# A change to a kernel

A Trainium2 kernel in raw Bass for eight cores. Each change is traced through the code before it is run; then its result is given, and at the end why.

## The inputs

From the reference program:

~~~python
kernel_name = 'mk_macaron_d1_jaxref_1024_81fb5f'
~~~

The reference program's inputs, by name, type and shape, before any split over the cores:

~~~text
L0_attn_u: float32 [8, 2048, 1024]
L0_attn_W_in: float32 [1024, 4384]
L0_attn_conv_w: float32 [2304, 4]
L0_attn_conv_b: float32 [2304]
L0_attn_dt_bias: float32 [32]
L0_attn_A_log: float32 [32]
L0_attn_norm_w: float32 [2048]
L0_attn_norm_b: float32 [2048]
L0_attn_W_out: float32 [2048, 1024]
L0_ffn_qweights: int32 [6, 1024, 1024]
L0_ffn_scales: float32 [6, 1024, 64]
L0_ffn_biases: float32 [6, 1024]
L0_ffn_lora_a: float32 [6, 32, 1024]
L0_ffn_lora_b: float32 [6, 1024, 32]
L0_ffn_ln_gamma: float32 [3, 1024]
L0_ffn_ln_beta: float32 [3, 1024]
~~~

## The kernel

This version passes the check below. Parts that the changes do not touch are left out, as marked.

~~~python
import numpy as np
import ml_dtypes
import concourse.bass as bass
import concourse.mybir as mybir
from concourse.bass_utils import run_bass_kernel_spmd
from concourse.alu_op_type import AluOpType
from contextlib import ExitStack
F32 = mybir.dt.float32
BF16 = mybir.dt.bfloat16
I32 = mybir.dt.int32
AF = mybir.ActivationFunctionType
OP = AluOpType
T = 2048
D = 1024
DI = 2048
DPROJ = 4384
# ... lines 17 to 23 stand in the diff
        "lsqm", "mu", "m2", "lvar", "lln", "lr", "nmr", "ha", "hw", "x1", "xst0", "xst1",
        "xst2", "l1mm", "l2mm", "yev", "ysq", "ystat", "yln", "yr", "ynm", "g", "res",
        "phase", "mconst", "mprep", "alx", "winc", "wi0", "wi1", "wi2", "wi3", "wi4", "wo0",
        "wo1", "xo0", "xo1", "xo2", "ost0", "ost1", "ost2", "projmm", "evac", "halo", "csil",
# ... lines 28 to 34 stand in the diff
    nc = bass.Bass("TRN2", target_bir_lowering=False)
    st = ExitStack()
    def din(name, shape, dt=F32):
        return nc.dram_tensor(name, shape, dt, kind="ExternalInput").ap()
# ... lines 39 to 53 left out
    cbias = din("cbias", [128, 18])
    dtb = din("dtb", [128, 1])
    alog = din("alog", [128, 1])
    identb = din("identb", [128, 128], BF16)
    trimask = din("trimask", [128, 128], BF16)
    mneg = din("mneg", [128, 512], BF16)
    onesbf = din("onesbf", [128, 128], BF16)
    onesf = din("onesf", [128, 128])
    i96 = din("i96", [96, 64], BF16)
    eind = din("eind", [96, 32 * 128], BF16)
    qind = din("qind", [12, 512], BF16)
    out_t = nc.dram_tensor("out", [D, T], F32, kind="ExternalOutput").ap()
    wdq = nc.dram_tensor("wdq", [6, D, D], BF16, kind="Internal").ap()
# ... lines 67 to 70 left out
    s = {n: st.enter_context(nc.semaphore(n)) for n in SEMS}
    def sb(stk, name, shape, dt=F32):
        return stk.enter_context(nc.sbuf_tensor(name, shape, dt))
    hb = sb(st, "hb", [128, 8 * T], BF16)
    onesb_sb = sb(st, "onesb_sb", [128, 128], BF16)
    bc_sb = sb(st, "bc_sb", [128, 48])
    lnw_sb = sb(st, "lnw_sb", [128, 24])
# ... lines 78 to 101 stand in the diff
        bnm = sb(fst, "bnm", [128, 3])
        evm_sb = sb(fst, "evm_sb", [128, 1])
        lbs = sb(fst, "lbs", [128, 4])
        rs = sb(fst, "rs", [128, 2])
        nwc_sb = sb(fst, "nwc_sb", [128, 16])
# ... lines 107 to 119 left out
        return (la_sb if och % 2 == 0 else lb_sb)[:]
# ... lines 121 to 138 stand in the diff
        bfm = sb(mst, "bfm", [128, 512], BF16)
        cfm = sb(mst, "cfm", [128, 2 * 512], BF16)
        btm = sb(mst, "btm", [128, 512], BF16)
        gms = sb(mst, "gms", [128, 2 * 512], BF16)
# ... lines 143 to 149 stand in the diff
        dtt = sb(mst, "dtt", [128, 128])
        dgt = sb(mst, "dgt", [128, 2 * 256])
        expa = sb(mst, "expa", [128, 3 * 512], BF16)
# ... lines 153 to 170 stand in the diff
            return [[] for _ in range(16)]
# ... lines 172 to 234 left out
    MIXORDER = mixer_order()
    UPOS = {u: i for i, u in enumerate(MIXORDER)}
    WORDER = [u for u in MIXORDER if u[0] in ("dt", "in", "z")]
    WPOS = {u: i for i, u in enumerate(WORDER)}
# ... lines 239 to 276 left out
    def hchunk(dc, t):
        return hb[:, dc * T + t * 512: dc * T + (t + 1) * 512]
    def ychunk(n, dc):
# ... lines 280 to 298 stand in the diff
            e.wait_ge(s["wb"], (0, 10, 16, 20, 48)[L])
        for dc in range(8):
            mm = e.matmul(out=bank(5), lhsT=onesb_sb[:], rhs=hchunk(dc, t),
                          start=dc == 0, stop=dc == 7)
        mm.then_inc(s["lsum"], 1)
        for dc in range(8):
            if dc % 4 == 0:
                e.wait_ge(s["xsq"], 2 * L + 1 + dc // 4)
            mm = e.matmul(out=bank(6), lhsT=onesb_sb[:], rhs=lsq[:, dc * 512:(dc + 1) * 512],
                          start=dc == 0, stop=dc == 7)
        mm.then_inc(s["lsqm"], 1)
    def pe_deq(e, k):
        w, dc = k // 8, k % 8
# ... lines 312 to 339 left out
        for dc in range(8):
# ... lines 341 to 363 left out
    def pe_linear(e, call, which, n):
# ... lines 365 to 375 left out
        for och in range(8):
# ... lines 377 to 379 left out
            for dc in range(8):
# ... lines 381 to 387 stand in the diff
            if which == 1 and call == 0 and n < 10 and och % 2 == 1:
# ... lines 389 to 404 left out
    def pe_ffn(e, call):
        if call == 0:
            e.wait_ge(s["c_small"], 16 * 8)
            e.wait_ge(s["bsp"], 4)
            for i in range(3):
# ... lines 410 to 423 stand in the diff
            return
# ... lines 425 to 427 left out
        elif kind == "in":
# ... lines 429 to 454 left out
        for dc in range(8):
# ... lines 456 to 503 left out
    def pe_xp(e, t, j):
# ... lines 505 to 507 left out
        src = xslot(t * 18 + 2 + j)
        for q in range(4):
            mm = e.transpose(out=ubank16(u)[:, q * 128:(q + 1) * 128],
                             in_=src[:, q * 128:(q + 1) * 128], identity=idb_sb[:])
        mm.then_inc(s["xpmm"], 1)
    def pe_decay(e, t, j):
        for h in (2 * j, 2 * j + 1):
            k = t * 32 + h
# ... lines 516 to 521 stand in the diff
            e.matmul(out=bank(4 + h % 2), lhsT=elhs[0:108, h * 128:(h + 1) * 128],
                     rhs=third(arhs, t)[0:108, :], start=False, stop=True).then_inc(s["emm"], 1)
    def pe_off(e, t, j):
# ... lines 525 to 527 left out
        if j == 0:
            e.wait_ge(s["sbc"], 16 * t + 16)
# ... lines 530 to 581 left out
    def pe_out(e, t, och):
# ... lines 583 to 585 left out
        for j in range(16):
# ... lines 587 to 589 left out
            if och == 0:
                e.wait_ge(s["yg"], t * 16 + j + 1)
            mm = e.matmul(out=ubank(u),
                          lhsT=wohalf(i)[:, j % 8 * 128:(j % 8 + 1) * 128],
                          rhs=yb[:, j * 512:(j + 1) * 512], start=j == 0, stop=j == 15)
            if j % 8 == 7:
# ... lines 596 to 607 stand in the diff
        pe_proj(e, ("dt", 1, 0))
# ... lines 609 to 615 left out
        for t in range(-1, 4):
# ... lines 617 to 647 left out
            if n < 4:
# ... lines 649 to 655 left out
                if n < 3:
# ... lines 657 to 667 stand in the diff
            e.tensor_copy(out=htile(L % 4, h),
                          in_=xhalf(j).rearrange("p (c t) -> p c t", c=4)).then_inc(s["xbc"], 1)
    def dve_ln_mid(e, L):
        e.wait_ge(s["lsum"], L + 1)
        e.tensor_scalar(out=mu_sb[:], in0=bank(5), scalar1=-1.0 / D, scalar2=None,
                        op0=OP.mult).then_inc(s["mu"], 1)
        e.wait_ge(s["lsqm"], L + 1)
        e.wait_ge(s["m2"], L + 1)
        e.scalar_tensor_tensor(out=v_sb[:], in0=bank(6), scalar=1.0 / D, in1=v_sb[:],
                               op0=OP.mult, op1=OP.subtract).then_inc(s["lvar"], 1)
    def dve_ln_scale(e, L, h):
        if h == 0:
            e.wait_ge(s["lr"], L + 1)
# ... lines 681 to 687 stand in the diff
    def dve_ln_shift(e, L, h):
        e.wait_ge(s["nmr"], L + 1)
        e.wait_ge(s["ha"], 2 * L + h + 1)
        a = e.tensor_tensor(out=htile(L % 4, h), in0=htile(L % 4, h),
                            in1=nmr_sb[:].unsqueeze(1).to_broadcast([128, 4, 512]), op=OP.add)
        if h == 1:
            a.then_inc(s["hw"], 1)
    def dve_ln_apply(e, L):
        for h in range(2):
            dve_ln_scale(e, L, h)
        for h in range(2):
            dve_ln_shift(e, L, h)
# ... lines 700 to 721 left out
    def dve_deq(e, k):
        w, dc = k // 8, k % 8
# ... lines 724 to 735 left out
        if even:
            e.tensor_scalar(out=nm[:], in0=rs[:, 0:1], scalar1=rs[:, 1:2], scalar2=-1.0 / D,
                            op0=OP.add, op1=OP.mult).then_inc(s["nm"], 1)
            e.wait_ge(s["nm"], (w // 2) * 8 + dc + 1)
        e.wait_ge(s["lomm"], k + 1)
        if w >= 4 and dc == 0:
            e.wait_ge(s["l1mm" if w == 4 else "l2mm"], 32)
            e.wait_ge(s["wdqst%d" % (w % 4)], 128)
# ... lines 744 to 755 stand in the diff
        e.wait_ge(s["wb"], 48)
        e.wait_ge(s["spl"], 30)
        e.tensor_copy(out=nwb.rearrange("p (j m) -> p j m", j=16),
                      in_=nwc_sb[:].unsqueeze(2).to_broadcast([128, 16, 128])
                      ).then_inc(s["nwp"], 1)
# ... lines 761 to 783 left out
    def dve_norm(e, N, h):
        e.wait_ge(s["yr"], N + 1)
        e.tensor_tensor(out=yhalf(N, h).rearrange("p (c t) -> p c t", c=4),
                        in0=yhalf(N, h).rearrange("p (c t) -> p c t", c=4),
                        in1=yr_sb[:].unsqueeze(1).to_broadcast([128, 4, 512]),
                        op=OP.mult).then_inc(s["ynm"], 1)
    def dve_res(e, call, n, och):
# ... lines 791 to 793 left out
        e.wait_ge(s["l2mm"], N * 8 + och + 1)
        e.scalar_tensor_tensor(out=hchunk(och, t), in0=bank(G % 3),
                               scalar=bc_sb[:, w * 8 + och:w * 8 + och + 1],
# ... lines 797 to 803 stand in the diff
                                   in0=htile(t, h), scalar=0.5,
                                   in1=xhalf(j).rearrange("p (c t) -> p c t", c=4),
                                   op0=OP.mult, op1=OP.add).then_inc(s["x1"], 1)
# ... lines 807 to 819 stand in the diff
        e.tensor_copy(out=bsp_sb[:, 0:48], in_=bc_sb[:]).then_inc(s["bsp"], 1)
        e.wait_ge(s["bsp"], 1)
        e.tensor_tensor(out=mu_sb[:, 0:48], in0=bc_sb[:], in1=bsp_sb[:, 0:48],
                        op=OP.subtract).then_inc(s["bsp"], 1)
        e.wait_ge(s["bsp"], 2)
        e.tensor_copy(out=bsp_sb[:, 48:96], in_=mu_sb[:, 0:48]).then_inc(s["bsp"], 1)
# ... lines 826 to 857 left out
    def dve_ffn(e, call):
        L0 = call * 8
# ... lines 860 to 872 stand in the diff
        for which, n in PHASES:
            N = call * 12 + n
# ... lines 875 to 886 stand in the diff
# ... lines 887 to 897 left out
                if call == 0 and n >= 10:
# ... lines 899 to 905 stand in the diff
                dve_ln_mid(e, n - 5)
            if n == 11:
                dve_hook(e, call, 2)
            for och in range(8):
# ... lines 910 to 920 left out
                if och == 4:
# ... lines 922 to 925 left out
                    if n < 2:
                        dve_ln_mid(e, L0 + 2 + n)
                    if call == 0 and n == 11:
# ... lines 929 to 940 stand in the diff
            e.wait_ge(s["adt"], t + 1)
            if t:
                e.wait_ge(s["expa"], t)
                e.wait_ge(s["spa"], 6 * t)
        e.tensor_tensor_scan(out=acum[:, q * 128:(q + 1) * 128], data0=onesf_sb[:],
                             data1=dta[:, q * 128:(q + 1) * 128], initial=0.0,
                             op0=OP.mult, op1=OP.add).then_inc(s["scan"], 1)
# ... lines 948 to 999 left out
    def dve_yo(e, t, j):
# ... lines 1001 to 1003 left out
        e.tensor_tensor(out=half(yos, k), in0=bank(7), in1=half(eas, k),
                        op=OP.mult).then_inc(s["yo"], 1)
    def dve_y(e, t, j):
        k = t * 16 + j
        e.wait_ge(s["ydmm"], k + 1)
        e.wait_ge(s["yo"], k + 1)
        e.tensor_tensor(out=half(yts, k), in0=bank(6), in1=half(yos, k),
                        op=OP.add).then_inc(s["ya"], 1)
        e.wait_ge(s["ya"], k + 1)
# ... lines 1013 to 1018 stand in the diff
        e.wait_ge(s["gsq"], t + 1)
        e.wait_ge(s["gm2"], t + 1)
        e.scalar_tensor_tensor(out=gvar[:], in0=ubank(("sq", t, 0)), scalar=1.0 / DI,
                               in1=gvar[:], op0=OP.mult, op1=OP.subtract).then_inc(s["gvar"], 1)
    def dve_sadd(e, t, q):
        for i in range(4):
            k = (t * 4 + q) * 4 + i
            e.wait_ge(s["stmm"], k + 1)
# ... lines 1027 to 1030 left out
    def dve_out(e, t, och):
        o = t * 8 + och
        x = xr[:, (o % 3) * 512:(o % 3) * 512 + 512]
        e.wait_ge(s["omm"], 2 * o + 2)
        e.wait_ge(s["xo%d" % (o % 3)], 16 * (o // 3 + 1))
        e.wait_ge(s["grr"], t + 1)
        e.tensor_tensor(out=ubank(("o", t, och)), in0=ubank(("o", t, och)), in1=grr[:],
                        op=OP.mult).then_inc(s["oscl"], 1)
        e.wait_ge(s["oscl"], o + 1)
        e.scalar_tensor_tensor(out=x, in0=ubank(("o", t, och)), scalar=bw_sb[:, och:och + 1],
                               in1=x, op0=OP.add, op1=OP.add).then_inc(s["oadd"], 1)
# ... lines 1042 to 1053 stand in the diff
        dve_silu(e, 0, 1)
        dve_tok(e, 0)
        dve_gmask(e, 0)
        for j in range(16):
            if j >= 1:
# ... lines 1059 to 1066 stand in the diff
            if t >= 0:
# ... lines 1068 to 1089 left out
            if n < 4:
                for kind, tt, i in loop2_units(t):
                    if kind == "st":
                        dve_sadd(e, n, i)
                    elif kind == "o":
                        dve_out(e, t, i)
# ... lines 1096 to 1108 stand in the diff
        e.wait_ge(s["mu"], L + 1)
        e.activation(out=v_sb[:], in_=mu_sb[:], func=AF.Square).then_inc(s["m2"], 1)
        e.wait_ge(s["lvar"], L + 1)
        e.activation(out=v_sb[:], in_=v_sb[:], func=AF.Ln, bias=eps_sb[:],
                     scale=1.0).then_inc(s["lln"], 1)
        e.wait_ge(s["lln"], L + 1)
        if L:
            e.wait_ge(s["hw"], L)
        e.activation(out=lr_sb[:], in_=v_sb[:], func=AF.Exp, scale=-0.5).then_inc(s["lr"], 1)
# ... lines 1118 to 1136 left out
        for dc in range(8):
# ... lines 1138 to 1148 left out
    def act_ffn(e, call):
        L0 = call * 8
        if call == 0:
            for dst, src in ((onesb_sb[:], onesbf), (sel_sb[:], seld), (bc_sb[:], biasc),
                             (lnw_sb[:], lnw3), (lnb_sb[:], lnb3), (evm_sb[:], evm),
                             (nwc_sb[:], nwc), (nbc_sb[:], nbc)):
                e.dma_start(out=dst, in_=src).then_inc(s["c_small"], 16)
            e.dma_start(out=la_f[:, 0:D], in_=lar[:, 0:D]).then_inc(s["c_la"], 16)
# ... lines 1157 to 1165 stand in the diff
                if n == 0:
                    act_ln_sq(e, L0 + 1)
# ... lines 1168 to 1183 left out
            if call == 0 and n in (9, 10):
                act_ln_r(e, n - 5)
            if call == 0 and n >= 9:
                act_wout(e, (2, 5, 7)[n - 9])
            if call == 0 and n == 10:
# ... lines 1189 to 1194 stand in the diff
                act_ln_sq(e, 6)
# ... lines 1196 to 1204 stand in the diff
        if U >= 3:
# ... lines 1206 to 1279 left out
    def act_gr(e, t):
        e.wait_ge(s["gvar"], t + 1)
        e.activation(out=gvar[:], in_=gvar[:], func=AF.Ln, bias=eps_sb[:], scale=1.0
                     ).then_inc(s["gln"], 1)
        e.wait_ge(s["gln"], t + 1)
        if t:
            e.wait_ge(s["oscl"], 8 * t)
        e.activation(out=grr[:], in_=gvar[:], func=AF.Exp, scale=-0.5).then_inc(s["grr"], 1)
    def act_sbc(e, t, q):
        for i in range(4):
            if t * 4 + q:
# ... lines 1291 to 1302 stand in the diff
        act_dt(e, 0)
        act_zsil(e, 0, 0)
# ... lines 1305 to 1310 stand in the diff
        act_dg(e, 0)
        act_bt(e, 0)
        act_dt_raw(e, 1)
# ... lines 1314 to 1322 stand in the diff
            n = t + 1
# ... lines 1324 to 1350 left out
                        act_zsil(e, n, j)
# ... lines 1352 to 1357 stand in the diff
                        act_zsil(e, n, i)
                    elif kind == "st" and i < 3:
# ... lines 1360 to 1362 left out
    def pool_wout(e, och):
        e.wait_ge(s["wocc"], och + 1)
# ... lines 1365 to 1393 stand in the diff
            e.wait_ge(s["winc"], 16 * 53)
# ... lines 1395 to 1414 left out
            e.tensor_copy(out=dsp[0:96, :], in_=dtr[0:96, :]).then_inc(s["sdp"], 1)
# ... lines 1416 to 1420 left out
            e.tensor_copy(out=dsp[32:64, :], in_=dtr[32:64, :]).then_inc(s["sdp"], 1)
            e.wait_ge(s["sdp"], 5 * t + 3)
            e.tensor_copy(out=dsp[64:96, :], in_=dtr[64:96, :]).then_inc(s["sdp"], 1)
# ... lines 1424 to 1476 left out
    def pool_sgm(e, t, q):
        for i in range(4):
            k = (4 * t + q) * 4 + i
            e.wait_ge(s["sbc"], k + 1)
            if k >= 4:
                e.wait_ge(s["sadd"], k - 3)
            d0 = (t % 2) * 256 + 128 + q * 32 + i * 8
            st = state[:, i * 512:(i + 1) * 512].rearrange("p (h v) -> p h v", h=8)
            e.tensor_tensor(out=st, in0=st,
                            in1=dgt[:, d0:d0 + 8].unsqueeze(2).to_broadcast([128, 8, 64]),
                            op=OP.mult).then_inc(s["sgm"], 1)
    def pool_xr(e, o):
# ... lines 1489 to 1500 stand in the diff
        o = t * 8 + och
        e.wait_ge(s["oadd"], o + 1)
# ... lines 1503 to 1516 stand in the diff
        for j in range(16):
# ... lines 1518 to 1544 left out
        for r in range(3):
            e.wait_ge(s["ost%d" % r], 16 * (11 if r < 2 else 10))
    def sp_x(e, call, j):
        i = j - (0, 16)[call]
        if j >= 3:
# ... lines 1550 to 1558 stand in the diff
                    in_=xdram(src, (i % 8) // 2, i % 2)).then_inc(s["xl%d" % (j % 3)], 16)
# ... lines 1560 to 1566 left out
        w, dc = k // 8, k % 8
# ... lines 1568 to 1571 left out
    def sp_w(e, w):
# ... lines 1573 to 1579 stand in the diff
            e.wait_ge(s["wb"], 48)
        if och >= 2:
            e.wait_ge(s["wocen"], och - 1)
            sp_wstore(e, och - 2)
        e.dma_start(out=wo_f(och), in_=woutp[och]).then_inc(s["wof%d" % (och % 2)], 16)
    def sp_wstore(e, och):
        e.wait_ge(s["wocen"], och + 1)
        e.dma_start(out=woutb[och], in_=wo_n(och)).then_inc(s["wost%d" % (och % 2)], 16)
    def sp_ffn(e, call):
        if call == 0:
            sp_scale(e, 0)
            sp_x(e, 0, 0)
            sp_x(e, 0, 1)
            for k in range(48):
# ... lines 1594 to 1612 stand in the diff
                            ("w", 6), ("w", 7), ("x", 15)):
                if kind == "w":
                    sp_wload(e, i)
                else:
# ... lines 1617 to 1630 stand in the diff
    def sp_wi(e, u):
# ... lines 1632 to 1637 stand in the diff
            U = u[1] * 18 + u[2]
            if U >= 3:
                e.wait_ge(s["cvmm"], U - 2)
            e.dma_start(out=dslot(U), in_=cdgb[u[2]]).then_inc(s["cdl%d" % (U % 3)], 16)
    def sp_wo(e, u):
        o = u[1] * 8 + u[2]
# ... lines 1644 to 1662 stand in the diff
    with nc.Block() as block:
# ... lines 1664 to 1672 stand in the diff
            dve_ffn(e, 0)
            stage_end(e, 1)
            dve_mixer(e)
            stage_end(e, 2)
# ... lines 1677 to 1700 left out
def host_inputs(inputs):
# ... lines 1702 to 1755 left out
    dtb = np.tile(dt_bias.reshape(32, 1), (4, 1))
    alog = np.tile(a_log.reshape(32, 1), (4, 1))
    identb = np.eye(128, dtype=ml_dtypes.bfloat16)
    tri = np.triu(np.ones((128, 128), np.float32)).astype(ml_dtypes.bfloat16)
    mneg = np.tile((np.triu(np.ones((128, 128), np.float32)) - 1.0) * 30000.0, (1, 4))
    mneg = mneg.astype(ml_dtypes.bfloat16)
    onesbf = np.ones((128, 128), dtype=ml_dtypes.bfloat16)
    onesf = np.ones((128, 128), np.float32)
    e3 = np.tile(np.eye(32, dtype=np.float32), (3, 1))
    i96 = np.concatenate([e3, -e3], axis=1).astype(ml_dtypes.bfloat16)
    eind = np.repeat(e3, 128, axis=1).astype(ml_dtypes.bfloat16)
    qind = -np.repeat(np.repeat(np.eye(4, dtype=np.float32), 3, axis=0), 128, axis=1)
    qind = qind.astype(ml_dtypes.bfloat16)
# ... lines 1769 to 1778 left out
def kernel(**inputs):
    in_maps = host_inputs(inputs)
    nc = build_program()
    res = run_bass_kernel_spmd(nc, in_maps, core_ids=list(range(8)))
    out = np.stack([np.asarray(r["out"]).T for r in res.results])
    return out.astype(np.float32)
~~~

## The check

Each version is built for the chip and then run in the instruction-level simulator with its race detector on. The run must end, and the outputs must be finite and agree with the reference within bounds. A version can fail by a data race, a semaphore race, a deadlock, NaN or inf, wrong values, a read of memory that it has not written, or a refusal by the build. The simulator fills memory that was never written with NaN and refuses most reads of bytes that still belong to an earlier tile.

## Change 1, to the kernel above

~~~diff
--- before.py
+++ after.py
@@ -17,7 +17,7 @@
 EPS = 1e-5
 NWI = 5
 NWO = 5
-NMCONST = 16 * 12
+NMCONST = 16 * 8
 SEMS = ("c_small", "c_la", "c_lb", "lab", "bsp", "bmm", "bmean", "bc", "sst", "spl", "q0",
         "q1", "q2", "q3", "scmm", "lomm", "tA", "nm", "wb", "wdqst0", "wdqst1", "wdqst2",
         "wdqst3", "wl0", "wl1", "wl2", "wl3", "xl0", "xl1", "xl2", "xbc", "xsq", "lsum",
@@ -28,7 +28,7 @@
         "dtrd", "dtx", "dtf", "adt", "scan", "expa", "sdp", "spa", "elhs", "tokmm", "dg",
         "dtt", "btmm", "btc", "gmm", "gmk", "xpmm", "xdt", "xdec", "sbc", "sgm", "stmm",
         "sadd", "zsil", "emm", "expe", "em", "offmm", "eamm", "eac", "yo", "ydmm", "ya",
-        "yg", "ysqz", "gsum", "gsq", "gm2", "gvar", "gln", "grr", "omm", "oadd", "xlast", "xlst", "nwp",
+        "yg", "ysqz", "gsum", "gsq", "gm2", "gvar", "gln", "grr", "omm", "oadd", "mrows", "mset", "x2", "xlast", "xlst", "nwp",
         "nbs", "wof0", "wof1", "wocc", "wosc", "womm", "wocen", "wost0", "wost1", "oscl",
         "asp0", "asp1", "cvmm", "xbs", "cdl0", "cdl1", "cdl2", "wo2", "wo3", "wo4")
 def build_program():
@@ -78,24 +78,33 @@
     lnb_sb = sb(st, "lnb_sb", [128, 24])
     eps_sb = sb(st, "eps_sb", [128, 1])
     bw_sb = sb(st, "bw_sb", [128, 8])
+    idb_sb = sb(st, "idb_sb", [128, 128], BF16)
+    tri_sb = sb(st, "tri_sb", [128, 128], BF16)
+    mneg_sb = sb(st, "mneg_sb", [128, 512], BF16)
+    onesf_sb = sb(st, "onesf_sb", [128, 128])
+    i96_sb = sb(st, "i96_sb", [128, 64], BF16)
+    cbh = sb(st, "cbh", [128, 18])
+    dtb_sb = sb(st, "dtb_sb", [128, 1])
+    alog_sb = sb(st, "alog_sb", [128, 1])
+    nega = sb(st, "nega", [128, 2])
     ps = st.enter_context(nc.psum_tensor("ps", [128, 4096], F32))
     with ExitStack() as fst:
         wbuf = sb(fst, "wbuf", [128, 4 * 8 * D], BF16)
+        lsq = sb(fst, "lsq", [128, 8 * 512], BF16)
+        mu_sb = sb(fst, "mu_sb", [128, 512])
+        v_sb = sb(fst, "v_sb", [128, 512])
+        lr_sb = sb(fst, "lr_sb", [128, 512], BF16)
+        nmr_sb = sb(fst, "nmr_sb", [128, 512], BF16)
+        yv_sb = sb(fst, "yv_sb", [128, 512])
+        xh = sb(fst, "xh", [128, 3 * 4 * 512])
         ybuf = sb(fst, "ybuf", [128, 2 * 8 * 512], BF16)
         sqb = sb(fst, "sqb", [128, 8 * 512], BF16)
-        lsq = sb(fst, "lsq", [128, 8 * 512], BF16)
-        xh = sb(fst, "xh", [128, 3 * 4 * 512])
         qi = sb(fst, "qi", [128, 4 * D], I32)
         sstage = sb(fst, "sstage", [128, 2 * D])
         spl = sb(fst, "spl", [128, 2 * 2 * D], BF16)
         la_sb = sb(fst, "la_sb", [128, 2 * D], BF16)
         lb_sb = sb(fst, "lb_sb", [128, 2 * D], BF16)
         sel_sb = sb(fst, "sel_sb", [128, 512], BF16)
-        mu_sb = sb(fst, "mu_sb", [128, 512])
-        v_sb = sb(fst, "v_sb", [128, 512])
-        lr_sb = sb(fst, "lr_sb", [128, 512], BF16)
-        nmr_sb = sb(fst, "nmr_sb", [128, 512], BF16)
-        yv_sb = sb(fst, "yv_sb", [128, 512])
         yr_sb = sb(fst, "yr_sb", [128, 512], BF16)
         bsp_sb = sb(fst, "bsp_sb", [128, 3 * 48], BF16)
         bm_sb = sb(fst, "bm_sb", [128, 24])
@@ -121,18 +130,20 @@
     def bank(i):
         return ps[:, i * 512:(i + 1) * 512]
     with ExitStack() as mst:
+        xdt = sb(mst, "xdt", [128, 4 * DI], BF16)
+        xdec = sb(mst, "xdec", [128, 2 * DI], BF16)
+        state = sb(mst, "state", [128, DI])
         wi = sb(mst, "wi", [128, NWI * 1024], BF16)
+        xb = sb(mst, "xb", [128, 2 * 512])
+        dtr = sb(mst, "dtr", [128, 512])
+        sbf = sb(mst, "sbf", [128, 4 * DI], BF16)
+        yb = sb(mst, "yb", [128, 16 * 512], BF16)
         wo = sb(mst, "wo", [128, NWO * 1024], BF16)
         zs = sb(mst, "zs", [128, 19 * 512], BF16)
-        yb = sb(mst, "yb", [128, 16 * 512], BF16)
-        xdt = sb(mst, "xdt", [128, 4 * DI], BF16)
-        xdec = sb(mst, "xdec", [128, 2 * DI], BF16)
-        sbf = sb(mst, "sbf", [128, 4 * DI], BF16)
-        state = sb(mst, "state", [128, DI])
         eb = sb(mst, "eb", [128, 2 * 1024], BF16)
+        xr = sb(mst, "xr", [128, 3 * 512])
         pre = sb(mst, "pre", [128, 3 * 516], BF16)
         cd = sb(mst, "cd", [128, 3 * 512], BF16)
-        xb = sb(mst, "xb", [128, 2 * 512])
         th = sb(mst, "th", [128, 2 * 512])
         xf = sb(mst, "xf", [128, 4 * 512], BF16)
         hal = sb(mst, "hal", [128, 18 * 4], BF16)
@@ -143,7 +154,6 @@
         elhs = sb(mst, "elhs", [128, 32 * 128], BF16)
         arhs = sb(mst, "arhs", [128, 3 * 512], BF16)
         dta = sb(mst, "dta", [128, 512])
-        dtr = sb(mst, "dtr", [128, 512])
         acum = sb(mst, "acum", [128, 512])
         dsp = sb(mst, "dsp", [128, 512], BF16)
         ende = sb(mst, "ende", [128, 512], BF16)
@@ -153,18 +163,8 @@
         eas = sb(mst, "eas", [128, 2 * 512], BF16)
         yos = sb(mst, "yos", [128, 2 * 512], BF16)
         yts = sb(mst, "yts", [128, 2 * 512], BF16)
-        xr = sb(mst, "xr", [128, 3 * 512])
         gvar = sb(mst, "gvar", [128, 512])
         grr = sb(mst, "grr", [128, 512])
-        idb_sb = sb(mst, "idb_sb", [128, 128], BF16)
-        tri_sb = sb(mst, "tri_sb", [128, 128], BF16)
-        mneg_sb = sb(mst, "mneg_sb", [128, 512], BF16)
-        onesf_sb = sb(mst, "onesf_sb", [128, 128])
-        i96_sb = sb(mst, "i96_sb", [128, 64], BF16)
-        cbh = sb(mst, "cbh", [128, 18])
-        dtb_sb = sb(mst, "dtb_sb", [128, 1])
-        alog_sb = sb(mst, "alog_sb", [128, 1])
-        nega = sb(mst, "nega", [128, 2])
     def loop1_units(t):
         n = t + 1
         if n > 3:
@@ -280,19 +280,26 @@
         return ybuf[:, (n % 2) * 4096 + dc * 512:(n % 2) * 4096 + (dc + 1) * 512]
     def yhalf(n, h):
         return ybuf[:, (n % 2) * 4096 + h * 2048:(n % 2) * 4096 + (h + 1) * 2048]
-    def wtile(w, dc):
-        return wbuf[:, (w % 4) * 8192 + dc * D:(w % 4) * 8192 + (dc + 1) * D]
+    def wtile(call, w, dc):
+        i = (w + 2 * call) % 4
+        return wbuf[:, i * 8192 + dc * D:i * 8192 + (dc + 1) * D]
     def xhalf(j):
         return xh[:, (j % 3) * 2048:(j % 3 + 1) * 2048]
     def xdram(src, t, h):
         return src.rearrange("(c p) t -> p c t", p=128)[:, 4 * h:4 * h + 4, t * 512:(t + 1) * 512]
     def stores_on_slot(j):
-        base = 8 if j < 16 else 24
-        earlier = len([i for i in range(8, 16) if i % 3 == j % 3]) if base == 24 else 0
-        return earlier + len([i for i in range(base, j + 1) if i % 3 == j % 3])
+        return len([i for i in range(8, j + 1) if i % 3 == j % 3])
+    def ln_in(e, L, h):
+        if L < 8:
+            e.wait_ge(s["xbc"], 2 * L + h + 1)
+        else:
+            e.wait_ge(s["x2"], 8 * (L - 8) + 4 * h + 4)
     def pe_ln(e, L):
         t = L % 4
-        e.wait_ge(s["xbc"], 2 * L + 2)
+        ln_in(e, L, 1)
+        if L == 8:
+            e.wait_ge(s["expe"], 128)
+            e.wait_ge(s["ya"], 64)
         if L:
             e.wait_ge(s["lvar"], L)
         if 1 <= L <= 4:
@@ -381,7 +388,7 @@
                 if which == 2 and och == 0:
                     e.wait_ge(s["g"], N * 8 + dc + 1)
                 mm = e.matmul(out=bank(G % 3),
-                              lhsT=wtile(w, dc)[:, och * 128:och * 128 + 128],
+                              lhsT=wtile(call, w, dc)[:, och * 128:och * 128 + 128],
                               rhs=hchunk(dc, t) if which == 1 else ychunk(n, dc),
                               start=dc == 0, stop=dc == 7)
             mm.then_inc(s["l1mm" if which == 1 else "l2mm"], 1)
@@ -410,14 +417,11 @@
                 mm = e.matmul(out=bank(7)[:, 0:48], lhsT=onesb_sb[:],
                               rhs=bsp_sb[:, i * 48:(i + 1) * 48], start=i == 0, stop=i == 2)
             mm.then_inc(s["bmm"], 1)
-        pe_ln(e, call * 8)
-        if call == 0:
+            pe_ln(e, 0)
             for k in range(8):
                 pe_deq(e, k)
         for which, n in PHASES:
             pe_linear(e, call, which, n)
-        if call == 0:
-            pe_ln(e, 7)
     def pe_unit_free(e, u):
         k = UPOS[u]
         if k < 4:
@@ -516,6 +520,7 @@
             if k >= 2:
                 e.wait_ge(s["expe"], k - 1)
             if h == 0:
+                e.wait_ge(s["mrows"], 64)
                 e.wait_ge(s["elhs"], 64 * (t + 1))
                 e.wait_ge(s["sadd"], 16 * (t + 1))
             e.matmul(out=bank(4 + h % 2), lhsT=idb_sb[:], rhs=mneg_sb[:], start=True, stop=False)
@@ -596,12 +601,16 @@
                 mm.then_inc(s["omm"], 1)
     def pe_mixer(e):
         e.wait_ge(s["mconst"], NMCONST)
+        e.wait_ge(s["res"], 96)
+        e.wait_ge(s["wocen"], 8)
+        e.wait_ge(s["hw"], 6)
         for u in (("dt", 0, 0), ("in", 0, 0), ("in", 0, 1), ("z", 0, 0), ("z", 0, 1)):
             pe_proj(e, u)
         pe_conv(e, 0, 0)
         pe_conv(e, 0, 1)
         for j in range(2, 6):
             pe_proj(e, ("z", 0, j))
+        pe_ln(e, 7)
         pe_tok(e, 0)
         pe_bt(e, 0)
         pe_G(e, 0)
@@ -657,11 +666,13 @@
                     pe_tok(e, n + 1)
             else:
                 for och in range(8):
+                    if och == 2:
+                        pe_ln(e, 8)
                     pe_out(e, t, och)
     def dve_cast(e, L):
         for h in range(2):
             j = 2 * L + h
-            if L < 4 or L >= 8:
+            if L < 4:
                 e.wait_ge(s["xl%d" % (j % 3)], 16 * (j // 3 + 1))
             else:
                 e.wait_ge(s["x1"], 2 * (L - 4) + h + 1)
@@ -681,7 +692,7 @@
             e.wait_ge(s["mu"], L + 1)
             e.tensor_tensor(out=nmr_sb[:], in0=mu_sb[:], in1=lr_sb[:],
                             op=OP.mult).then_inc(s["nmr"], 1)
-        e.wait_ge(s["xbc"], 2 * L + h + 1)
+        ln_in(e, L, h)
         e.tensor_tensor(out=htile(L % 4, h), in0=htile(L % 4, h),
                         in1=lr_sb[:].unsqueeze(1).to_broadcast([128, 4, 512]),
                         op=OP.mult).then_inc(s["ha"], 1)
@@ -744,12 +755,12 @@
         for h in range(2):
             if even:
                 a = e.scalar_tensor_tensor(
-                    out=wtile(w, dc)[:, h * 512:h * 512 + 512],
+                    out=wtile(0, w, dc)[:, h * 512:h * 512 + 512],
                     in0=qf[:, q0 + h * 512:q0 + h * 512 + 512], scalar=nm[:],
                     in1=bank(5 + h), op0=OP.add, op1=OP.add)
             else:
                 a = e.tensor_tensor(
-                    out=wtile(w, dc)[:, h * 512:h * 512 + 512],
+                    out=wtile(0, w, dc)[:, h * 512:h * 512 + 512],
                     in0=qf[:, q0 + h * 512:q0 + h * 512 + 512], in1=bank(5 + h), op=OP.add)
         a.then_inc(s["wb"], 1)
     def dve_wprep(e):
@@ -797,7 +808,7 @@
                                in1=hchunk(och, t), op0=OP.add, op1=OP.add).then_inc(s["res"], 1)
     def dve_hook(e, call, t):
         for h in range(2):
-            j = (8, 24)[call] + 2 * t + h
+            j = (8, 16)[call] + 2 * t + h
             e.wait_ge(s["xl%d" % (j % 3)], 16 * (j // 3 + 1))
             e.wait_ge(s["res"], (call * 12 + 8 + t) * 8 + 4 * h + 4)
             e.scalar_tensor_tensor(out=xhalf(j).rearrange("p (c t) -> p c t", c=4),
@@ -807,13 +818,19 @@
         if call == 0:
             dve_cast(e, 4 + t)
     def dve_hook_chunk(e, och):
-        j = 30 + och // 4
+        j = 22 + och // 4
         x = xhalf(j)[:, (och % 4) * 512:(och % 4) * 512 + 512]
         if och % 4 == 0:
             e.wait_ge(s["xl%d" % (j % 3)], 16 * (j // 3 + 1))
         e.wait_ge(s["res"], 23 * 8 + och + 1)
         e.scalar_tensor_tensor(out=x, in0=hchunk(och, 3), scalar=0.5, in1=x,
                                op0=OP.mult, op1=OP.add).then_inc(s["xlast"], 1)
+    def dve_mprep(e):
+        e.wait_ge(s["mconst"], NMCONST)
+        e.tensor_scalar(out=cbh[:], in0=cbh[:], scalar1=0.5, scalar2=None, op0=OP.mult)
+        e.wait_ge(s["alx"], 1)
+        e.tensor_scalar(out=nega[:, 1:2], in0=nega[:, 0:1], scalar1=-1.0, scalar2=None,
+                        op0=OP.mult).then_inc(s["mprep"], 1)
     def dve_prep(e):
         e.memset(ap=eps_sb[:], constant=float(EPS))
         e.wait_ge(s["c_small"], 16 * 8)
@@ -860,13 +877,11 @@
         if call == 0:
             dve_split(e, 0)
             dve_prep(e)
-        dve_cast(e, L0)
-        dve_ln_mid(e, L0)
-        if call == 0:
+            dve_cast(e, 0)
+            dve_ln_mid(e, 0)
             dve_deq(e, 0)
             dve_deq(e, 1)
-        dve_ln_apply(e, L0)
-        if call == 0:
+            dve_ln_apply(e, 0)
             for k in range(2, 8):
                 dve_deq(e, k)
             dve_split(e, 1)
@@ -875,12 +890,13 @@
             if which == 1:
                 k0 = 8 + 4 * n
                 if call == 0 and n == 10:
+                    dve_mprep(e)
                     dve_wprep(e)
                 if n >= 10:
                     dve_hook(e, call, n - 10)
                     if call == 0:
                         dve_wout(e, (0, 3)[n - 10])
-                if n == 0:
+                if n == 0 and call == 0:
                     dve_cast(e, L0 + 1)
                 if call == 0 and n == 1:
                     dve_split(e, 2)
@@ -899,7 +915,7 @@
                     dve_wout(e, (1, 4)[n - 10])
                 dve_sq(e, N, 1)
                 continue
-            if n < 2:
+            if n < 2 and call == 0:
                 dve_cast(e, L0 + 2 + n)
             late = call == 0 and n in (9, 10)
             if late:
@@ -929,12 +945,7 @@
                         dve_ln_mid(e, 6)
                 if och == 6 and n < 2:
                     dve_ln_apply(e, L0 + 2 + n)
-        if call == 0:
-            dve_ln_apply(e, 6)
-            dve_hook(e, 0, 3)
-            dve_ln_mid(e, 7)
-            dve_ln_apply(e, 7)
-        else:
+        if call == 1:
             dve_hook_chunk(e, 7)
     def dve_scan(e, t, q):
         if q == 0:
@@ -1013,6 +1024,9 @@
         e.wait_ge(s["zsil"], k + 1)
         if t:
             e.wait_ge(s["omm"], 16 * t)
+        if k == 0:
+            for i in range(13, 16):
+                e.wait_ge(s["xst%d" % (i % 3)], 16 * stores_on_slot(i))
         e.tensor_tensor(out=yb[:, j * 512:(j + 1) * 512], in0=half(yts, k),
                         in1=zslot(t, j), op=OP.mult).then_inc(s["yg"], 1)
     def dve_gvar(e, t):
@@ -1042,12 +1056,9 @@
     def dve_mixer(e):
         e.memset(ap=state[:], constant=0.0)
         e.memset(ap=hal[:], constant=0.0)
-        e.memset(ap=expa[:], constant=0.0)
-        e.wait_ge(s["mconst"], NMCONST)
-        e.tensor_scalar(out=cbh[:], in0=cbh[:], scalar1=0.5, scalar2=None, op0=OP.mult)
-        e.wait_ge(s["alx"], 1)
-        e.tensor_scalar(out=nega[:, 1:2], in0=nega[:, 0:1], scalar1=-1.0, scalar2=None,
-                        op0=OP.mult).then_inc(s["mprep"], 1)
+        e.memset(ap=expa[:], constant=0.0).then_inc(s["mset"], 1)
+        dve_ln_apply(e, 6)
+        dve_hook(e, 0, 3)
         for q in range(4):
             dve_scan(e, 0, q)
         dve_silu(e, 0, 0)
@@ -1059,8 +1070,14 @@
                 dve_silu(e, 0, 1 + j)
             if j >= 3:
                 dve_xdt(e, 0, j - 3)
-            if 8 <= j < 12:
-                dve_scan(e, 1, j - 8)
+            if j == 0:
+                dve_ln_mid(e, 7)
+            if 2 <= j < 4:
+                dve_ln_scale(e, 7, j - 2)
+            if 4 <= j < 6:
+                dve_ln_shift(e, 7, j - 4)
+            if 9 <= j < 13:
+                dve_scan(e, 1, j - 9)
         dve_silu(e, 0, 17)
         for t in range(-1, 4):
             n = t + 1
@@ -1096,13 +1113,21 @@
             else:
                 for och in range(8):
                     dve_out(e, t, och)
+                    if och == 1:
+                        dve_ln_mid(e, 8)
+                    if 3 <= och < 5:
+                        dve_ln_scale(e, 8, och - 3)
+                    if 5 <= och < 7:
+                        dve_ln_shift(e, 8, och - 5)
             if n < 3:
                 dve_tok(e, n + 1)
     def act_ln_sq(e, L):
         for h in range(2):
-            e.wait_ge(s["xbc"], 2 * L + h + 1)
+            ln_in(e, L, h)
             if L:
                 e.wait_ge(s["lsqm"], L)
+            if L == 8:
+                e.wait_ge(s["offmm"], 64)
             e.activation(out=lsq[:, h * 2048:(h + 1) * 2048].rearrange("p (c t) -> p c t", c=4),
                          in_=htile(L % 4, h), func=AF.Square).then_inc(s["xsq"], 1)
     def act_ln_r(e, L):
@@ -1157,9 +1182,8 @@
             e.dma_start(out=lb_f[:, 0:D], in_=lbr[:, 0:D]).then_inc(s["c_lb"], 16)
             e.dma_start(out=la_f[0:64, D:2 * D], in_=lar[0:64, D:2 * D]).then_inc(s["c_la"], 16)
             e.dma_start(out=lb_f[0:64, D:2 * D], in_=lbr[0:64, D:2 * D]).then_inc(s["c_lb"], 16)
-        act_ln_sq(e, L0)
-        act_ln_r(e, L0)
-        if call == 0:
+            act_ln_sq(e, 0)
+            act_ln_r(e, 0)
             e.wait_ge(s["bc"], 1)
         for which, n in PHASES:
             if which == 1:
@@ -1189,6 +1213,9 @@
                 act_wout(e, 6)
             if n < 11:
                 act_r(e, call * 12 + n + 1)
+            if call == 0 and n == 6:
+                e.wait_ge(s["mconst"], NMCONST)
+                e.activation(out=nega[:, 0:1], in_=alog_sb[:], func=AF.Exp).then_inc(s["alx"], 1)
             if n < 2:
                 act_ln_r(e, L0 + 2 + n)
             if call == 0 and n == 11:
@@ -1196,9 +1223,6 @@
                 act_ln_r(e, 6)
             if n < 11:
                 act_gelu(e, call, n + 1)
-        if call == 0:
-            act_ln_sq(e, 7)
-            act_ln_r(e, 7)
     def act_pre(e, t, u):
         U = t * 18 + u
         e.wait_ge(s["projmm"], WPOS[("in", t, u)] + 1)
@@ -1291,12 +1315,11 @@
                 e.wait_ge(s["sadd"], (t * 4 + q) * 4 - 3 + i)
             if t:
                 e.wait_ge(s["offmm"], 16 * t)
+            if t * 4 + q == 0:
+                e.wait_ge(s["hw"], 8)
             e.copy(out=sbf[:, q * DI + i * 512:q * DI + (i + 1) * 512],
                    in_=state[:, i * 512:(i + 1) * 512]).then_inc(s["sbc"], 1)
     def act_mixer(e):
-        e.wait_ge(s["mconst"], NMCONST)
-        e.activation(out=nega[:, 0:1], in_=alog_sb[:], func=AF.Exp).then_inc(s["alx"], 1)
-        e.wait_ge(s["mprep"], 1)
         act_dt_raw(e, 0)
         act_pre(e, 0, 0)
         act_pre(e, 0, 1)
@@ -1305,6 +1328,7 @@
         act_zsil(e, 0, 1)
         act_conv(e, 0, 0)
         act_conv(e, 0, 1)
+        act_ln_sq(e, 7)
         for j in range(2, 6):
             act_zsil(e, 0, j)
         act_expa(e, 0)
@@ -1314,9 +1338,11 @@
         act_dt(e, 1)
         for j in range(16):
             act_pre(e, 0, 2 + j)
+            if j == 0:
+                act_ln_r(e, 7)
             if j >= 1:
                 act_conv(e, 0, 1 + j)
-            if j == 13:
+            if j == 14:
                 act_expa(e, 1)
         act_conv(e, 0, 17)
         for t in range(-1, 4):
@@ -1352,6 +1378,9 @@
             if t >= 0:
                 act_gm2(e, t)
                 act_gr(e, t)
+            if t == 3:
+                act_ln_sq(e, 8)
+                act_ln_r(e, 8)
             if n < 4:
                 for kind, tt, i in loop2_units(t):
                     if kind == "z":
@@ -1365,29 +1394,31 @@
         w = wo_f(och).rearrange("p (j m) -> p j m", j=16)
         e.tensor_tensor(out=w, in0=w, in1=nwc_sb[:].unsqueeze(2).to_broadcast([128, 16, 128]),
                         op=OP.mult).then_inc(s["wosc"], 1)
+    def pool_hook(e, call, i):
+        j = (8, 16)[call] + i
+        e.wait_ge(s["x1"], call * 8 + i + 1)
+        e.dma_start(out=xdram(out_t, i // 2, i % 2),
+                    in_=xhalf(j).rearrange("p (c t) -> p c t", c=4)
+                    ).then_inc(s["xst%d" % (j % 3)], 16)
     def pool_ffn(e, call):
         if call == 0:
             for k in range(48):
                 w, dc = k // 8, k % 8
                 e.wait_ge(s["wb"], k + 1)
                 e.dma_start(out=wdq[w, dc * 128:(dc + 1) * 128, :],
-                            in_=wtile(w, dc)).then_inc(s["wdqst%d" % (w % 4)], 16)
+                            in_=wtile(0, w, dc)).then_inc(s["wdqst%d" % (w % 4)], 16)
                 if k >= 13:
                     e.dma_start(out=winb[k - 13], in_=winp[k - 13]).then_inc(s["winc"], 16)
                 if k >= 30:
                     e.dma_start(out=cdgb[k - 30], in_=cdg[k - 30]).then_inc(s["winc"], 16)
-        for i in range((8, 6)[call]):
+        for i in range(6):
             if call == 0:
-                for och in ((0, 1), (2,), (3,), (4,), (5, 6), (7,), (), ())[i]:
+                for och in ((0, 1), (2,), (3,), (4,), (5, 6), (7,))[i]:
                     pool_wout(e, och)
-            j = (8, 24)[call] + i
-            e.wait_ge(s["x1"], call * 8 + i + 1)
-            e.dma_start(out=xdram(out_t, i // 2, i % 2),
-                        in_=xhalf(j).rearrange("p (c t) -> p c t", c=4)
-                        ).then_inc(s["xst%d" % (j % 3)], 16)
-        last = (15, 29)[call]
-        for j in range(last - 2, last + 1):
-            e.wait_ge(s["xst%d" % (j % 3)], 16 * stores_on_slot(j))
+            pool_hook(e, call, i)
+        if call == 1:
+            for j in range(19, 22):
+                e.wait_ge(s["xst%d" % (j % 3)], 16 * stores_on_slot(j))
         if call == 0:
             for q in range(4):
                 e.wait_ge(s["wdqst%d" % q], 128 * (1 + (q < 2)))
@@ -1489,12 +1520,19 @@
         t, och = o // 8, o % 8
         if o >= 3:
             e.wait_ge(s["ost%d" % (o % 3)], 16 * (o // 3))
+            e.wait_ge(s["x2"], o - 2)
+        if o == 0:
+            for i in range(13, 16):
+                e.wait_ge(s["xst%d" % (i % 3)], 16 * stores_on_slot(i))
         e.dma_start(out=xr[:, (o % 3) * 512:(o % 3) * 512 + 512],
                     in_=out_t[och * 128:(och + 1) * 128, t * 512:(t + 1) * 512]
                     ).then_inc(s["xo%d" % (o % 3)], 16)
     def pool_out(e, t, och):
         pool_store(e, t, och)
         o = t * 8 + och
+        e.wait_ge(s["projmm"], WPOS[("z", t, 15)] + 1)
+        e.tensor_copy(out=hchunk(och, t), in_=xr[:, (o % 3) * 512:(o % 3) * 512 + 512]
+                      ).then_inc(s["x2"], 1)
         if 1 <= o < 30:
             pool_xr(e, o + 2)
     def pool_store(e, t, och):
@@ -1503,14 +1541,15 @@
         e.dma_start(out=out_t[och * 128:(och + 1) * 128, t * 512:(t + 1) * 512],
                     in_=xr[:, (o % 3) * 512:(o % 3) * 512 + 512]).then_inc(s["ost%d" % (o % 3)], 16)
     def pool_mixer(e):
+        pool_hook(e, 0, 6)
+        pool_hook(e, 0, 7)
+        e.wait_ge(s["mset"], 1)
         pool_conv(e, 0, 0)
         pool_conv(e, 0, 1)
-        e.wait_ge(s["mprep"], 1)
         for part in range(3):
             pool_dt(e, 0, part, 1)
         pool_acum(e, 0, 0, 1)
         pool_acum(e, 0, 1, 1)
-        e.wait_ge(s["mconst"], NMCONST)
         pool_elhs(e, 0)
         for o in range(3):
             pool_xr(e, o)
@@ -1550,9 +1589,7 @@
             p = j - 3
             if p < 16:
                 e.wait_ge(s["xbc"], p + 1)
-            elif p < 24:
-                e.wait_ge(s["xbc"], p + 1)
-            if 8 <= p < 16 or p >= 24:
+            if p >= 8:
                 e.wait_ge(s["xst%d" % (p % 3)], 16 * stores_on_slot(p))
         src = xin if call == 0 else out_t
         e.dma_start(out=xhalf(j).rearrange("p (c t) -> p c t", c=4),
@@ -1573,7 +1610,7 @@
         if w >= 4:
             e.wait_ge(s["l1mm" if w == 4 else "l2mm"], 96 + 32)
         for dc in range(8):
-            e.dma_start(out=wtile(w, dc), in_=wdq[w, dc * 128:(dc + 1) * 128, :]
+            e.dma_start(out=wtile(1, w, dc), in_=wdq[w, dc * 128:(dc + 1) * 128, :]
                         ).then_inc(s["wl%d" % (w % 4)], 16)
     def sp_wload(e, och):
         if och == 0:
@@ -1594,19 +1631,19 @@
                 sp_q(e, k)
                 if k in (4, 6, 9, 10, 13, 15):
                     sp_x(e, 0, {4: 2, 6: 3, 9: 4, 10: 5, 13: 6, 15: 7}[k])
+                if k == 20:
+                    for dst, src in ((idb_sb[:], identb), (tri_sb[:], trimask),
+                                     (mneg_sb[:], mneg), (onesf_sb[:], onesf),
+                                     (i96_sb[0:96, :], i96), (cbh[:], cbias), (dtb_sb[:], dtb),
+                                     (alog_sb[:], alog)):
+                        e.dma_start(out=dst, in_=src).then_inc(s["mconst"], 16)
                 if k in (7, 12, 18, 26, 34):
                     sp_scale(e, {7: 1, 12: 2, 18: 3, 26: 4, 34: 5}[k])
         else:
-            sp_x(e, 1, 16)
-            sp_x(e, 1, 17)
-            sp_w(e, 0)
-            sp_x(e, 1, 18)
-            sp_x(e, 1, 19)
-            sp_w(e, 1)
-            for j in range(20, 24):
-                sp_x(e, 1, j)
-            for w in range(2, 6):
+            for w in range(4, 6):
                 sp_w(e, w)
+            for r in range(3):
+                e.wait_ge(s["ost%d" % r], 16 * (11 if r < 2 else 10))
         if call == 0:
             for kind, i in (("w", 0), ("w", 1), ("x", 8), ("x", 9), ("x", 10), ("w", 2), ("w", 3),
                             ("x", 11), ("x", 12), ("w", 4), ("x", 13), ("w", 5), ("x", 14),
@@ -1617,14 +1654,16 @@
                     sp_x(e, 0, i)
             sp_wstore(e, 6)
             sp_wstore(e, 7)
+            for u in WORDER[:NWI]:
+                sp_wi(e, u)
             e.wait_ge(s["wost0"], 64)
             e.wait_ge(s["wost1"], 64)
         else:
             for i in range(8):
-                sp_x(e, 1, 24 + i)
+                sp_x(e, 1, 16 + i)
             for och in range(8):
                 e.wait_ge(s["xlast"], och + 1)
-                x = xhalf(30 + och // 4)[:, (och % 4) * 512:(och % 4) * 512 + 512]
+                x = xhalf(22 + och // 4)[:, (och % 4) * 512:(och % 4) * 512 + 512]
                 e.dma_start(out=out_t[och * 128:(och + 1) * 128, 3 * 512:4 * 512],
                             in_=x).then_inc(s["xlst"], 16)
             e.wait_ge(s["xlst"], 128)
@@ -1632,6 +1671,10 @@
         k = WPOS[u]
         if k >= NWI:
             e.wait_ge(s["projmm"], k - NWI + 1)
+        if k == 0:
+            e.wait_ge(s["winc"], 16 * 53)
+            e.wait_ge(s["l2mm"], 64)
+            e.wait_ge(s["wdqst3"], 128)
         e.dma_start(out=wi[:, (k % NWI) * 1024:(k % NWI + 1) * 1024],
                     in_=winb[wrow(u)]).then_inc(s["wi%d" % (k % NWI)], 16)
         if u[0] == "in":
@@ -1644,19 +1687,31 @@
         for i in (2 * o, 2 * o + 1):
             if i >= NWO:
                 e.wait_ge(s["omm"], i - NWO + 1)
+            if i == 0:
+                for k in range(13, 16):
+                    e.wait_ge(s["xst%d" % (k % 3)], 16 * stores_on_slot(k))
             e.dma_start(out=wohalf(i), in_=woutb[u[2]][:, (i % 2) * 1024:(i % 2 + 1) * 1024]
                         ).then_inc(s["wo%d" % (i % NWO)], 16)
     def sp_mixer(e):
-        for dst, src in ((idb_sb[:], identb), (tri_sb[:], trimask), (mneg_sb[:], mneg), (onesf_sb[:], onesf),
-                         (i96_sb[0:96, :], i96), (elhs[0:96, :], eind),
-                         (arhs[96:108, 0:512], qind), (arhs[96:108, 512:1024], qind),
-                         (arhs[96:108, 1024:1536], qind), (cbh[:], cbias), (dtb_sb[:], dtb), (alog_sb[:], alog)):
-            e.dma_start(out=dst, in_=src).then_inc(s["mconst"], 16)
+        for dst, src in ((elhs[0:96, :], eind), (arhs[96:108, 0:512], qind),
+                         (arhs[96:108, 512:1024], qind), (arhs[96:108, 1024:1536], qind)):
+            e.dma_start(out=dst, in_=src).then_inc(s["mrows"], 16)
         for u in MIXORDER:
-            if u[0] in ("dt", "in", "z"):
+            if u in WORDER[NWI:]:
                 sp_wi(e, u)
             elif u[0] == "o":
                 sp_wo(e, u)
+        e.wait_ge(s["projmm"], len(WORDER))
+        e.wait_ge(s["stmm"], 64)
+        e.wait_ge(s["sadd"], 64)
+        e.wait_ge(s["sbc"], 64)
+        e.wait_ge(s["csil"], 72)
+        e.wait_ge(s["sdp"], 20)
+        sp_w(e, 0)
+        sp_w(e, 1)
+        e.wait_ge(s["ydmm"], 64)
+        sp_w(e, 2)
+        sp_w(e, 3)
     def stage_end(e, k):
         e.drain().then_inc(s["phase"], 1)
         e.wait_ge(s["phase"], 5 * k)
@@ -1664,9 +1719,10 @@
         @block.tensor
         def _(e):
             pe_ffn(e, 0)
-            stage_end(e, 1)
+            e.drain().then_inc(s["phase"], 1)
             pe_mixer(e)
-            stage_end(e, 2)
+            e.drain().then_inc(s["phase"], 1)
+            e.wait_ge(s["oadd"], 32)
             pe_ffn(e, 1)
         @block.vector
         def _(e):
~~~

### Trace

1. The diff in order.
- NMCONST becomes 128. New semaphores `mrows`, `mset`, `x2`.
- Constants (`idb_sb` … `nega`) move to the outer stack. The FFN stack and the mixer stack are reordered.
- `wtile(call, w, dc)` rotates by two slots in call 1. `stores_on_slot` counts from 8. `ln_in` waits on `x2` for L ≥ 8.
- `pe_ffn`, `dve_ffn` and `act_ffn` lose LN 7 and call 1's opening LN; LN 7 and LN 8 go into the mixer. `dve_ln_apply(e, 6)` and `dve_hook(e, 0, 3)` move there too.
- `dve_mprep` and the alog Exp move into the FFN.
- `pool_ffn` does six hooks. Its wait on `xst` at the end is kept only for call 1. `pool_mixer` does hooks 6 and 7.
- `pool_out` copies xr into hb and raises `x2`. `sp_x` j now runs to 23.
- SP loads the first five `wi` tiles in the FFN and four call-1 weights at the end of the mixer. New `xst` waits stand in `dve_y`, `pool_xr` and `sp_wo`.
- The tensor queue no longer waits for `phase` at the two stage ends.

2. Constant counts. Eight DMAs at k == 20 give 8 × 16 = 128 = NMCONST. Four DMAs raise `mrows` to 64, and `pe_decay` waits 64. `mset` is raised once and waited at 1. These close. The alog Exp reads `alog_sb` after `mconst` 128, and `dve_mprep` waits `alx` 1 before reading `nega`. It closes.

3. Byte maps, both stacks starting at the same base, since the first ExitStack closes before the second opens. FFN: wbuf 0–65536 (four slots of 16384), lsq –73728, mu –75776, v –77824, lr –78848, nmr –79872, yv –81920, xh 81920–106496 (slots at 81920, 90112, 98304), ybuf –122880.
Mixer: xdt 0–16384, xdec –24576, state –32768, wi 32768–43008, xb –47104, dtr –49152, sbf –65536, yb 65536–81920, wo –92160, zs 92160–111616, eb –115712, xr –121856. Total space changes little, so no sum is needed.

4. Early `wi`. Does anything still use bytes 32768–43008 when SP writes them before the barrier? They lie wholly in wbuf slot 2 (32768–49152), which in call 0 is `wtile(0, 2, dc)`: `i = (w + 2 * call) % 4` gives 2 for w = 2. The slot's readers are the PE (w = 2, phases n 4–7) and the Pool stores `wdq[w, ...] <- wtile(0, w, dc)`, which raise `wdqst%d % (w % 4)`, so `wdqst2`.
`sp_wi` at k == 0 waits `winc` 848, `l2mm` 64 and `wdqst3` 128. `l2mm` 64 is eight phases of eight chunks, so the PE has finished with w = 2. `wdqst3` counts the w = 3 stores, in slot 3. Nothing printed on SP's path waits `wdqst2`: the printed `dve_deq` wait is only for w ≥ 4, giving `wdqst0` and `wdqst1`, and Pool's wait over all four comes after its DMAs with no increment to SP shown before this load.
The store of w = 3 is issued later on the same Pool queue. The Trainium skill (DMA page) says that two DMAs on one queue are not ordered in completion, only that the earlier reads finish before the later one completes on one SDMA engine, and that a full semaphore is the ordering an author has. Each store spreads its 128 partitions over the 16 engines in the same way, so by that wording the earlier read may be finished when `wdqst3` reaches 128. This place is therefore doubtful rather than certain.

5. The hook stores. `pool_hook(e, 0, 5)` has j = 13, slot 1: bytes 90112–98304 are read by a DMA that raises `xst1`. Formerly `pool_ffn` ended with waits on `xst` for j = 13, 14, 15 before the barrier. Now `if call == 1:` guards them, so Pool reaches `e.drain()` with store 13 possibly in flight. A drain waits for the engine to go idle; whether Pool's drain also waits for its DMAs is left open here.
Stores on slot 1 up to 13 are j = 10 and 13, so completion means `xst1` ≥ 32. Who waits that? `sp_x` for j = 13 waits p = 10, `xst1` 16. The last `sp_x` of call 0, j = 15, waits p = 12 on `xst0`. `dve_y` at k == 0, `pool_xr` at o == 0 and `sp_wo` at i == 0 wait 32, all in the mixer.

6. Which mixer buffers alias that slot? wo covers 90112–92160 and zs covers 92160–98304, its first six tiles of 1024 bytes. `sp_wo` holds its own `xst` wait before the first wo load, so wo closes. yb (over lsq … yv) waits through `yg`, and its `xst` waits come in time too. xr lies over ybuf and has its wait for the DRAM.
zs is written by `act_zsil`: `act_zsil(e, 0, 0)`, `(0, 1)`, then `(0, j)` for j 2–5, all near the start of `act_mixer`. The slot rule of zs is in left-out lines; with the 19-tile ring the six tiles of t = 0 would naturally be tiles 0–5, and any rule that uses those tiles for t = 0 meets xh slot 1 or slot 2.

7. Is the ACT write ordered after store 13 by another route? ACT waits the barrier, which counts Pool's drain. `act_zsil(0, 0)` then needs the z projection from the PE. The PE waits `mconst`, `res` 96, `wocen` 8, `hw` 6, and `wi` data; the `wi` gate is `winc`, `l2mm` and `wdqst3`. None of these follows `xst1` 32.
The drain apart, Pool waits it only in `pool_xr(e, 0)`, which stands after `pool_conv`, `pool_dt`, `pool_acum` and `pool_elhs`, while ACT's z tiles 0 and 1 come before `act_conv(e, 0, 0)`. SP's and DVE's waits come later: `dve_y` needs `zsil` itself. The diff adds no wait to `act_zsil`, and the passing code needed none there because Pool waited before the barrier. So, unless Pool's drain covers the DMA, an ACT write and a DMA read of the same bytes have no printed ordering.

8. Slot 2, j = 14: store by `pool_hook(e, 0, 6)` in the mixer, and DVE's `dve_hook(e, 0, 3)` reads and writes it as well. zs tiles 6–13 lie there. Those z tiles come in the t = −1 loop after Pool has passed `pool_xr(e, 0)`'s waits, possibly through later Pool work. The linking lines are left out, so this is not decided.

9. Tensor without barrier waits. `phase` ≥ 5 could take the PE's second increment only if the PE finished the mixer first, and the PE needs DVE and ACT results from after their barrier. It closes. `pe_ln(e, 7)` waits `xbc` 16 from `dve_hook(e, 0, 3)`, which needs `x1`, `xl`, `res` and LN 6 results; no cycle shows. The LN 7 sums sit in banks 5 and 6; whether the next mixer writer of those banks waits `lvar` 8 stands in left-out lines.

10. End-of-mixer weight loads. `wtile(1, 0)` is slot 2 (wi, xb, dtr) and `wtile(1, 1)` is slot 3 (sbf). The PE reads of sbf need `offmm` 64, which is not in the list; but the earlier loop reaches `sp_wo` with i = 63, which waits `omm` 59, and that follows `yg` 64. It closes. `sp_w(2)` and `sp_w(3)` load slots 0 and 1 after `ydmm` 64, which covers xdt and xdec.

11. `x2` copy. `hchunk(och, t)` is overwritten after `projmm` reaches z(t, 15), and xr is reused after `x2` ≥ o − 2. It closes; both operands are SBUF, legal for Pool.

12. Weighing. If Pool's drain does not cover its DMA, the removed Pool wait leaves store 13 unordered with the first z tiles, which a happens-before detector reports on any schedule. The `wdqst3` gate on bytes of slot 2 is a second place of the same kind. The finished amount of time between them may hide either fault on values, but not from a race check. The forecast is a data race, with the unseen zs ring rule as the main reservation.

Verdict before the run: it fails with a data race (chance of passing: 22 in 100).

### Result

The version read memory that it had not written, or went out of bounds.

~~~text
RuntimeError: Attempt to read data for sbuf tensor yb (id: 57) accessed memory that's potentially conflicting with
  - lsq (line 73, 
~~~

## Trying a fix

The message, cut after `lsq (line 73,`, reports a read of `yb` (id 57) on bytes that now belong to `lsq`. Both begin at byte 65536: `wbuf` takes 65536 bytes, and so do `xdt` through `sbf`. `pe_out(e, 3, och)` reads all of `yb` for every och, yet `act_ln_sq(e, 8)` rewrites `lsq` after `offmm` 64, which frees `sbf`, not `yb`. The reordered mixer allocations set this off. The waits fit a layout 16384 bytes higher: `hw` 8 and `offmm` for `sbf`, `xst` for `yb` and `wo`, `l2mm`/`wdqst3` for `wi`. A repair must put 16384 bytes of buffers free by then after `xdt`: `elhs` (8192), `eb` (4096), `xf` (4096). That also cures `zs` over `xh` and `wi` over slot 2; delaying LN 8 would not.

~~~diff
--- before.py
+++ after.py
@@ -132,4 +132,7 @@
     with ExitStack() as mst:
         xdt = sb(mst, "xdt", [128, 4 * DI], BF16)
+        elhs = sb(mst, "elhs", [128, 32 * 128], BF16)
+        eb = sb(mst, "eb", [128, 2 * 1024], BF16)
+        xf = sb(mst, "xf", [128, 4 * 512], BF16)
         xdec = sb(mst, "xdec", [128, 2 * DI], BF16)
         state = sb(mst, "state", [128, DI])
@@ -141,10 +144,8 @@
         wo = sb(mst, "wo", [128, NWO * 1024], BF16)
         zs = sb(mst, "zs", [128, 19 * 512], BF16)
-        eb = sb(mst, "eb", [128, 2 * 1024], BF16)
         xr = sb(mst, "xr", [128, 3 * 512])
         pre = sb(mst, "pre", [128, 3 * 516], BF16)
         cd = sb(mst, "cd", [128, 3 * 512], BF16)
         th = sb(mst, "th", [128, 2 * 512])
-        xf = sb(mst, "xf", [128, 4 * 512], BF16)
         hal = sb(mst, "hal", [128, 18 * 4], BF16)
         bfm = sb(mst, "bfm", [128, 512], BF16)
@@ -152,5 +153,4 @@
         btm = sb(mst, "btm", [128, 512], BF16)
         gms = sb(mst, "gms", [128, 2 * 512], BF16)
-        elhs = sb(mst, "elhs", [128, 32 * 128], BF16)
         arhs = sb(mst, "arhs", [128, 3 * 512], BF16)
         dta = sb(mst, "dta", [128, 512])
~~~

`sbf` now covers exactly `lsq` to `yv`, `yb` covers `xh` slots 0 and 1, and `wi`, `xb`, `dtr` fill weight slot 3, so the existing waits match their bytes. The mixer total is unchanged. The new risk is `sp_w(e, 3)` over `elhs`, `eb` and `xf`; `ydmm` 64 and the earlier `omm` 59, which follows `yg` 64, likely cover their readers. A PSUM bank or count fault in left-out lines could still show, but the fit of every gate weighs for a pass. Chance of passing: 85 in 100.

The patched version passed the check.

The pass confirms that moving `elhs`, `eb` and `xf` behind `xdt` cures the fault; the patched version was not run on a chip. It adds no wait and keeps LN 8 inside the output loop, so no part of the change is given up. The patch takes `zs` off `xh` and `wi` off slot 2, but "That also cures" claims more than was shown: no run reported either as a fault. "A repair must" is too strong for the reported fault: holding back LN 8's writes until the last `pe_out` has read yb would cure it too, but would give up the placing of LN 8 inside the output loop. That `ydmm` 64 and `omm` 59 cover the moved buffers' readers rests partly on left-out lines.

## Why change 1 failed

Bytes of a buffer may be written only after the last use of those bytes by every buffer that shares them, and a wait that frees one buffer need not free its neighbour. This fault needs two moves of change 1: the new addresses, and LN 8 in the mixer, where `act_ln_sq(e, 8)` waits for `offmm` 64 but not for the last `omm`; `pe_ln(e, 8)` stands at `if och == 2:`, and its square matmuls wait for ACT's squares before the same PE queue runs `pe_out` for och 2–7. Before the change the second FFN began after `stage_end(e, 2)`, which protected yb. A chip would be harmed: the code has it multiply squares as yb.

The trace in hindsight. No step visited `pe_ln(e, 8)` between `pe_out` calls, or `act_ln_sq(e, 8)`. Step 3 had the map, but step 6 closed yb with "waits through `yg`, and its `xst` waits come in time too". That tests yb's first write, not its last read. Step 9 asked about LN 7 alone. Setting `if och == 2:` beside the map would have shown the fault.

Steps 5–7 followed store 13 against zs. The overlap is real in that layout, but no run shows a race there. Step 7's reason for the earlier kernel is also wrong: there zs lay at 20480–39936, inside wbuf, and xh at 98304–122880, so `act_zsil` needed no wait for store 13 whatever Pool did. The patched version has no such overlap: zs starts at 108544, past xh. yb and wo lie over xh instead, behind the `xst` waits in `dve_y` and `sp_wo`.

In the patched layout wi moves to 49152–59392, slot 3, which is what `wdqst3` counts. Step 12 was also wrong to call the old `wdqst3` gate "a second place of the same kind". Within one ring a later packet's write comes after an earlier packet's read, and the stores of w = 2 and w = 3 have the same shape and the same queue. If they spread over the rings alike, as step 4 takes them to, `wdqst3` 128 already follows the reads of slot 2.

To carry over. When a later phase's work is moved into the tail of an earlier one whose buffers share addresses, check each buffer it writes against the last use of whatever lies on those bytes, and whether the write is ordered after that use, by a wait of its own or through a chain of others.
